# A change to a kernel

A Trainium2 kernel in raw Bass. Each change is traced through the code before it is run; then its result is given, and at the end why.

## The inputs

The reference program's inputs, by name, type and shape:

~~~text
L0_attn_x: float32 [8, 512, 128]
L0_ffn_weight: float32 [128, 128]
L1_attn_w_qkv: float32 [3072, 128]
L1_attn_w_out: float32 [128, 1024]
L1_attn_b_out: float32 [128]
L1_attn_ln_g: float32 [64]
L1_attn_ln_b: float32 [64]
L1_attn_w1: float32 [16, 64]
L1_attn_b1: float32 [16]
L1_attn_w2: float32 [1, 16]
L1_attn_b2: float32 [1]
L1_ffn_attn_norm_w: float32 [128]
L1_ffn_ffn_norm_w: float32 [128]
L1_ffn_wq: float32 [128, 128]
L1_ffn_wk: float32 [32, 128]
L1_ffn_wv: float32 [32, 128]
L1_ffn_wo: float32 [128, 128]
L1_ffn_gate_w: float32 [8, 128]
L1_ffn_expert_w: float32 [8, 128, 128]
~~~

## The kernel

This version passes the check below. Parts that the changes do not touch are left out, as marked.

~~~python
import concourse.bass as bass
from concourse import mybir
from contextlib import ExitStack
FP32 = mybir.dt.float32
BF16 = mybir.dt.bfloat16
ALU = mybir.AluOpType
ACT = mybir.ActivationFunctionType
AX = mybir.AxisListType
B, S, D = 8, 512, 128
R = 4
SEG = 64
TILES = B * R
CT = 8
CHUNKS = TILES // CT
# ... lines 15 to 21 stand in the diff
VW = 32
QT = S // 128
SLOTS = 6
# ... lines 25 to 33 left out
class Phase:
    def __init__(self, nc, ctx, tag=""):
        self.nc, self.ctx, self.tag, self.all_sems = nc, ctx, tag, []
    def sb(self, name, shape, dt=FP32):
        return self.ctx.enter_context(self.nc.sbuf_tensor(self.tag + name, shape, dt))
    def ps(self, name, shape, dt=FP32):
        return self.ctx.enter_context(self.nc.psum_tensor(self.tag + name, shape, dt))
    def sem(self, name):
        self.all_sems.append(self.nc.alloc_semaphore(name=self.tag + name))
        return self.all_sems[-1]
# ... lines 44 to 46 left out
    def sems(self, names):
        return {n: self.sem(n) for n in names.split()}
def dilated_and_ternary_phase(nc, top, dram):
    with ExitStack() as ctx:
        ph = Phase(nc, ctx, "a_")
        sm = ph.sems(
            "loaded_first loaded zeroed ones eps ident_bf "
            "tern_abs tern_scale tern_steps tern_low tern_full part1 rest1 part2 parts parts_psum parts_out "
            "mean_w mean_w_out centred_psum centred "
            "s1_stats s1_mv s1_std s1_rstd s1_norm s1_n s1_nT_psum s1_nT s1_scores s1_E s1_sum s1_sq s1_O s1_ostats s1_omv "
            "s1_var s1_ostd s1_orstd s1_x s1_shift "
# ... lines 58 to 61 left out
        chunks = range(CHUNKS)
# ... lines 63 to 92 left out
        scale = ph.sb("scale", [128, 1])
# ... lines 94 to 98 left out
        done = [c + 1 for c in chunks]
        per_tile = lambda a: a.rearrange("p (t o) -> p t o", o=1).broadcast_to([128, CT, D])
        FIRST = (("ident", top.ident), ("ffn_weight", w), ("hadamard", top.hadamard), ("centre", top.centre))
# ... lines 102 to 115 stand in the diff
                    for t in range(CT):
                        last = nc.vector.bn_stats(st[s][c][:, t, :], src(t))
                    last.then_inc(sm[s + "stats"], 1)
# ... lines 119 to 122 left out
                def ternary_weights():
                    dve.wait_ge(sm["loaded_first"], 16 * len(FIRST))
                    nc.vector.tensor_copy(top.ident_bf[:, :], top.ident[:, :]).then_inc(sm["ident_bf"], 1)
# ... lines 126 to 139 left out
                    nc.vector.tensor_tensor(w[:, :], pos[:, :], low[:, :], ALU.subtract).then_inc(sm["tern_full"], 1)
# ... lines 141 to 143 left out
                    nc.vector.tensor_tensor(rest[:, :], w[:, :], part[:, 0, :], ALU.subtract).then_inc(sm["rest1"], 1)
# ... lines 145 to 149 left out
                def mean_weights():
                    dve.wait_ge(sm["loaded"], 16 * len(OTHERS))
                    nc.vector.tensor_reduce(
                        top.w_qmeanT[:, :], top.w_qkvT[:, 0:HEADS * DH].rearrange("p (h d) -> p d h", h=HEADS),
                        AX.X, ALU.add).then_inc(sm["mean_w"], 1)
# ... lines 155 to 157 left out
                def weights_home():
                    dve.wait_ge(sm["parts_psum"], 1)
# ... lines 160 to 172 stand in the diff
                def norm1(c):
                    dve.wait_ge(sm["s1_std"], done[c])
                    nc.vector.reciprocal(rs1[c][:, :], std1[c][:, :]).then_inc(sm["s1_rstd"], 1)
# ... lines 176 to 179 left out
                def sums(c):
                    dve.wait_ge(sm["s1_E"], done[c])
                    nc.vector.tensor_reduce(den[c][:, :], expS[c][:, :, :], AX.X, ALU.add).then_inc(sm["s1_sum"], 1)
# ... lines 183 to 193 left out
                def add1(c):
                    dve.wait_ge(sm["s1_ostd"], done[c])
                    nc.vector.reciprocal(ors1[c][:, :], ostd1[c][:, :]).then_inc(sm["s1_orstd"], 1)
# ... lines 197 to 262 left out
                def stats3(c):
# ... lines 264 to 270 left out
                    nc.vector.tensor_scalar(small3[c][:, :], mv["s3_"][c][:, :, 1], LN_EPS, LN_EPS * LN_EPS,
                                            ALU.mult, ALU.add).then_inc(sm["s3_small"], 1)
                def norm3(c):
                    dve.wait_ge(sm["s3_std"], done[c])
                    nc.vector.reciprocal(rs3[c][:, :], std3[c][:, :]).then_inc(sm["s3_rstd"], 1)
# ... lines 276 to 282 left out
                def qnorm(c):
                    dve.wait_ge(sm["s3_qstd"], done[c])
                    nc.vector.reciprocal(qrs[c][:, :], qstd[c][:, :]).then_inc(sm["s3_qrstd"], 1)
# ... lines 286 to 289 left out
                def score(c):
# ... lines 291 to 295 left out
                    nc.vector.tensor_reduce(dots[c], weighed[c], AX.X, ALU.add).then_inc(sm["s3_sum"], 1)
# ... lines 297 to 305 left out
                clamp(1); qnorm(0); clamp(2); clamp(3); ostats2(1); ostats2(2)
                add2(1); add2(2); score(0); stats3(1); norm3(0); ostats2(3)
# ... lines 308 to 314 stand in the diff
                    act.wait_ge(sm[ready], done[c])
                    nc.scalar.activation(out[c][:, :], src, ACT.Sqrt, bias=bias).then_inc(sm[s], 1)
# ... lines 317 to 329 left out
                def exponential(c):
                    act.wait_ge(sm["zeroed"], done[c])
                    act.wait_ge(sm["s1_scores"], done[c])
                    for a in range(2):
                        seg = slice(SEG * a, SEG * a + SEG)
                        last = nc.scalar.activation(expS[c][seg, :, seg], PS[c][seg, :, seg], ACT.Exp,
                                                    scale=float(D) ** -0.5)
# ... lines 337 to 382 left out
            def _(pool):
                def ones_row(c):
                    pool.wait_ge(sm["s2_q"], done[c])
                    pool.wait_ge(sm["ones"], done[c])
                    nc.gpsimd.memset(HT[c][DH:DH + 1, :], 1.0).then_inc(sm["ones"], 1)
                def normalise3(c):
                    pool.wait_ge(sm["s3_rstd"], done[c])
                    pool.wait_ge(sm["s1_O"], done[c])
                    pool.wait_ge(sm["ones"], 1 + CHUNKS)
                    for t in range(CT):
                        last = nc.gpsimd.tensor_scalar(n[c][:, t, :], X[c][:, t, :], mv["s3_"][c][:, t, 0:1],
                                                       rs3[c][:, t:t + 1], ALU.subtract, ALU.mult)
                    last.then_inc(sm["s3_n"], 1)
                nc.gpsimd.memset(top.eps_rms[:, :], RMS_EPS)
                nc.gpsimd.memset(top.eps[:, :], LN_EPS).then_inc(sm["eps"], 1)
                for c in chunks:
                    nc.gpsimd.memset(expS[c][:, :, :], 0.0).then_inc(sm["zeroed"], 1)
                nc.gpsimd.memset(top.ones_bf[:, :], 1.0).then_inc(sm["ones"], 1)
                ones_row(0); ones_row(1); ones_row(2); ones_row(3); normalise3(0); normalise3(1)
                normalise3(2); normalise3(3)
            @block.tensor
            def _(pe):
# ... lines 405 to 408 left out
                def mm(out, lhsT, rhs, start=True, stop=True):
                    return nc.tensor.matmul(out, lhsT, rhs, start=start, stop=stop)
# ... lines 411 to 446 left out
                def turned_weights():
# ... lines 448 to 451 left out
                    mm(centred, top.centre[:, :], top.w_qmeanT[:, :]).then_inc(sm["centred_psum"], 1)
# ... lines 453 to 463 left out
                def means(c):
# ... lines 465 to 472 left out
                def gate(c):
                    pe.wait_ge(sm["s3_H"], done[c])
                    pe.wait_ge(sm["ones"], done[c] + 1)
# ... lines 476 to 485 left out
                turned_z(3); gate(2); gate(3)
        ph.close()
def gated_attention_phase(nc, top, dram):
# ... lines 489 to 511 stand in the diff
        QK = ph.sb("QK", [128, HEADS // 2, 2, B * TOP_K])
        V = ph.sb("V", [128, NQ, HEADS * DH])
# ... lines 514 to 522 left out
        OT = [ph.sb(f"OT{Q}", [128, HEADS // 2, 128]) for Q in range(NQ)]
        P0 = ph.ps("P0", [128, 4, 512])
        P1 = ph.ps("P1", [128, 4, 512])
# ... lines 526 to 599 stand in the diff
                dve.wait_ge(sm["v_psum"], 1)
                nc.vector.tensor_copy(V[:, :, :], P1[:, :, :].rearrange("p (Q a) n -> p Q (a n)", a=2))\
                    .then_inc(sm["v_out"], 1)
# ... lines 603 to 606 left out
                nc.vector.tensor_copy(ya[:, :], P0[0:B, 1, 0:D]).then_inc(sm["yu_copy"], 1)
                dve.wait_ge(sm["yu_copy"], 1)
                nc.vector.tensor_tensor(yu[:, :], ya[:, :], top.b_out[:, :], ALU.add).then_inc(sm["yu"], 1)
                nc.vector.tensor_tensor(dY[:, :], P0[0:B, 1, D:2 * D], ya[:, :], ALU.subtract).then_inc(sm["dy"], 1)
                for Q in range(NQ):
                    dve.wait_ge(sm["dots_psum"], Q + 1)
                    dots = (P0, P1)[Q][:, :, :].rearrange("p a (h k) -> p (a h) k", k=128)
                    for j in range(2):
                        rows = slice(32 * j, 32 * j + 32)
                        last = nc.vector.tensor_copy(diag[Q][rows, :, :], dots[rows, :, rows])
                    last.then_inc(sm["diag_d"], 1)
                for Q in range(NQ):
# ... lines 619 to 624 left out
                    nc.vector.tensor_tensor(diag[Q][:, :, :], diag[Q][:, :, :], bcast(dmax[Q][:, :], TOP_K),
                                            ALU.subtract).then_inc(sm["centred"], 1)
                for Q in range(NQ):
                    dve.wait_ge(sm["probs"], Q + 1)
                    nc.vector.tensor_reduce(dsum[Q][:, :], diag[Q][:, :, :], AX.X, ALU.add).then_inc(sm["dsum"], 1)
# ... lines 630 to 634 left out
                    nc.vector.reciprocal(dsum[Q][:, :], dsum[Q][:, :]).then_inc(sm["rden"], 1)
                    dve.wait_ge(sm["rden"], Q + 1)
                    nc.vector.tensor_tensor(diag[Q][:, :, :], diag[Q][:, :, :], bcast(dsum[Q][:, :], TOP_K),
                                            ALU.mult).then_inc(sm["probs_n"], 1)
                    dve.wait_ge(sm["probs_n"], Q + 1)
                    dve.wait_ge(sm["zeroed"], 1 + NQ)
                    for j in range(4):
                        rows = slice(32 * j, 32 * j + 32)
                        last = nc.vector.transpose(PT[Q][rows, :, rows], diag[Q][rows, :, :])
                    last.then_inc(sm["blocks"], 1)
                for Q in range(NQ):
# ... lines 646 to 649 left out
                for Q in range(NQ):
                    dve.wait_ge(sm["Y_psum"], Q + 1)
                    nc.vector.tensor_copy(top.Y[Q][:, :], (P0, P1)[Q][:, 2, 0:D])
# ... lines 653 to 660 stand in the diff
                for Q in range(NQ):
                    act.wait_ge(sm["dots_psum"], Q + 1)
                    dots = (P0, P1)[Q][:, :, :].rearrange("p a (h k) -> p (a h) k", k=128)
                    for j in range(2, 4):
                        rows = slice(32 * j, 32 * j + 32)
                        last = nc.scalar.activation(diag[Q][rows, :, :], dots[rows, :, rows], ACT.Copy)
                    last.then_inc(sm["diag_a"], 1)
                for Q in range(NQ):
                    act.wait_ge(sm["centred"], Q + 1)
                    nc.scalar.activation(em[Q][:, :], dmax[Q][:, :], ACT.Exp, scale=-float(DH) ** -0.5)
                    nc.scalar.activation(diag[Q][:, :, :], diag[Q][:, :, :], ACT.Exp, scale=float(DH) ** -0.5)\
                        .then_inc(sm["probs"], 1)
            @block.tensor
            def _(pe):
                def mm(out, lhsT, rhs, start=True, stop=True):
                    return nc.tensor.matmul(out, lhsT, rhs, start=start, stop=stop)
                def keep_busy(bank, times):
                    for _ in range(times):
                        mm(bank[0:64, 0:3 * D], top.ident_bf[:, 0:64], top.ternT[:, :, :])
                by_row = P1[0:B, 0, :].rearrange("b (p r) -> b r p", r=R)
                score = top.score[:, :].rearrange("p (b r) -> p r b", r=R)
# ... lines 682 to 718 stand in the diff
                            last = mm((P1, P0)[half][:, i, 256 * k:256 * k + 256], top.w_qkvT[:, w:w + 128],
                                      gq[:, :, :])
# ... lines 721 to 738 left out
                for Q in range(NQ):
# ... lines 740 to 744 left out
                    for h in range(HEADS):
                        rows = slice(DH * (h % 2), DH * (h % 2) + DH)
# ... lines 747 to 750 left out
                pe.wait_ge(sm["diag_d"], NQ)
                pe.wait_ge(sm["diag_a"], NQ)
                keep_busy(P1[:, 3, :], 24)
                for Q in range(NQ):
                    pe.wait_ge(sm["blocks"], Q + 1)
                    for h in range(HEADS):
                        rows = slice(DH * (h % 2), DH * (h % 2) + DH)
# ... lines 758 to 772 left out
def scores(nc, top, dst, c, k, f):
    rows = slice(64 * (k % 2), 64 * (k % 2) + SLOTS * HD4)
# ... lines 775 to 777 left out
        last = nc.tensor.matmul(dst[:, at:at + w], top.Qs[c][rows, h % 8, 128 * q:128 * q + 128],
                                top.Ks[c][rows, h // 4 % 2, 0:w], start=True, stop=True)
# ... lines 780 to 783 left out
        last = nc.vector.tensor_tensor_reduce(
            out=junk[:, at:at + w], in0=src[:, at:at + w], in1=top.wide_mask[:, 512 - w:512], scale=1.0,
            scalar=LOWEST, op0=ALU.add, op1=ALU.max, accum_out=top.mx[c][:, q, ORDER[k]:ORDER[k] + 1])
# ... lines 787 to 796 left out
def projection_phase(nc, top, dram):
    with ExitStack() as ctx:
        ph = Phase(nc, ctx, "c_")
        sm = ph.sems("rms_bias y_psum y_stats y_mv y_std y_rstd x y_shift shift x_stats x_mv std rstd norm a n4 aT_psum aT "
                     "q_psum k_psum v_psum q1 k1 qr kr q2 k2 q3 k3 v_ready zeroed ones")
# ... lines 802 to 824 left out
        with nc.Block() as block:
            @block.sync
            def _(sp):
                for n in batches:
                    c = n % 3
                    for slot, times, qpart, kpart in PAIRS:
                        sp.wait_ge(sm["q3"], n + 1)
                        sp.wait_ge(sm["k3"], n + 1)
                        sp.dma_start(dram["q_store"](n, slot, times), Qp[c][:, qpart:qpart + times, :])\
                            .then_inc(top.stored[n], 16)
                        sp.dma_start(dram["k_store"](n, slot, times),
                                     Kp[c][:, kpart:kpart + 1, :].broadcast_to([KVD, times, S]))\
                            .then_inc(top.stored[n], 16)
                    if n in (1, 2):
                        sp.wait_ge(sm["ones"], 2)
                        for u in two:
                            load_stack(sp, top, dram, n - 1, u)
            @block.gpsimd
            def _(pool):
                def normed(n):
                    pool.wait_ge(sm["norm"], n + 1)
                    for t in range(R):
                        last = nc.gpsimd.tensor_scalar(N4[:, R * n + t, :], X[:, R * n + t, :], x_mv[n][:, t, 0:1],
                                                       rs[n][:, 0, t:t + 1], ALU.subtract, ALU.mult)
                    last.then_inc(sm["n4"], 1)
                def third_parts(n):
                    pool.wait_ge(sm["k2"], n + 1)
                    nc.gpsimd.tensor_tensor(Kp[n % 3][:, 2, :], Kr[n % 2][:, :], Kp[n % 3][:, 1, :], ALU.subtract)\
                        .then_inc(sm["k3"], 1)
                    pool.wait_ge(sm["q2"], n + 1)
                    nc.gpsimd.tensor_tensor(Qp[n % 3][:, 2, :], Qr[n % 2][:, :], Qp[n % 3][:, 1, :], ALU.subtract)\
                        .then_inc(sm["q3"], 1)
                nc.gpsimd.memset(rms_bias[:, :], RMS_EPS * LN_EPS).then_inc(sm["rms_bias"], 1)
                for c in two:
                    nc.gpsimd.memset(top.Ks[c][:, :, :], -1.0).then_inc(sm["ones"], 1)
                nc.gpsimd.memset(top.V4[:, :, :, HD4:VW], 0.0).then_inc(sm["zeroed"], 1)
                pool.wait_ge(sm["zeroed"], 1)
                nc.gpsimd.memset(top.V4[:, :, :, HD4:HD4 + 1], 1.0).then_inc(sm["zeroed"], 1)
                for turn in TURNS:
                    if turn - 2 in batches:
                        third_parts(turn - 2)
                    if turn - 1 in batches:
                        normed(turn - 1)
            @block.vector
            def _(dve):
# ... lines 870 to 944 left out
            def _(act):
# ... lines 946 to 991 left out
            def _(pe):
                def mm(out, lhsT, rhs, start=True, stop=True):
                    return nc.tensor.matmul(out, lhsT, rhs, start=start, stop=stop)
                def keep_busy(n, times):
                    for _ in range(times):
                        mm(PK[n % 2][64:128, 0:3 * D], top.ident_bf[:, 0:64], top.ternT[:, :, :])
                def attended(n):
                    wait(pe, sm["x"], n - 1)
                    rows = slice(TOP_K * (n % 4), TOP_K * (n % 4) + TOP_K)
# ... lines 1001 to 1047 left out
by_batch = lambda a: a.rearrange("p (b n) t -> p b (n t)", b=2)
def choose(nc, dve, top, c, logits):
    sm, best, logit, index, pick = top.moe, top.best[c], top.logit[c], top.index[c], top.pick[c]
    dve.wait_ge(sm["rrms"], c + 1)
    dve.wait_ge(sm["logits"], c + 1)
    nc.vector.tensor_tensor(logit[:, :, :], logits, wide(top.rr[c][:, :], NE), ALU.mult).then_inc(sm["scale"], 1)
    dve.wait_ge(sm["scale"], c + 1)
    for t in range(CT):
        last = nc.vector.max(best[:, t, :], logit[:, t, :])
# ... lines 1057 to 1060 left out
        last = nc.vector.max_index(index[:, t, :], best[:, t, :], logit[:, t, :])
# ... lines 1062 to 1066 left out
        last = nc.vector.tensor_tensor(
            pick[:, j, :, :], wide(top.indexf[c][:, :, j], NE),
            top.iota[:, 0:NE].rearrange("p (o e) -> p o e", o=1).broadcast_to([128, CT, NE]), ALU.is_equal)
    last.then_inc(sm["pick1"], 1)
def weigh(nc, dve, top, c):
    sm, w, pick = top.moe, top.w[c], top.pick[c]
# ... lines 1073 to 1092 left out
        last = nc.tensor.transpose(PA[:, t, :], src[:, t, :], top.ident[:, :])
# ... lines 1094 to 1098 left out
        last = nc.tensor.matmul(PA[:, t, :], lhsT, top.wo4T[:, :], start=True, stop=True)
# ... lines 1100 to 1103 left out
        last = nc.tensor.matmul(logits[:, NE * t:NE * t + NE], top.oT[c][:, t // 4, 128 * (t % 4):128 * (t % 4) + 128],
                                top.gate_expT[:, 0:NE], start=True, stop=True)
# ... lines 1106 to 1110 left out
        last = nc.tensor.matmul(dst[:, a, :], tokens, top.gate_expT[:, NE + 512 * a:NE + 512 * a + 512], start=True, stop=True)
    return last
def causal_attention_phase(nc, top, dram):
    with ExitStack() as ctx:
        ph = Phase(nc, ctx, "d_")
        sm = ph.sems("part1 rest1 part2 rest2 parts mT_psum mT ST P masked PV O_sb O_T O_raw rden O_tok half_power")
# ... lines 1117 to 1120 left out
        rows_stored = [ph.sem(f"rows_stored{c}") for c in two]
        rows_in = [ph.sem(f"rows_in{c}") for c in two]
# ... lines 1123 to 1127 left out
        P = [ph.sb(f"P{k}", [128, 2, PAIRW]) for k in range(4)]
# ... lines 1129 to 1139 left out
        half = lambda a, n: slice(64 * a, 64 * a + n)
# ... lines 1141 to 1175 left out
        with nc.Block() as block:
            @block.sync
            def _(sp):
                def max_rows(n, m, c):
                    sp.wait_ge(sm["mT"], n + 1)
                    sp.dma_start(dram["m_store"](c), mT[c][:, :]).then_inc(rows_stored[c], 16)
                    sp.wait_ge(rows_stored[c], 16 * m + 16)
                    for a in two:
                        at = 64 * a + ROWS
                        sp.dma_start(Qs[c][at:at + 3, :, :], dram["m_load"](c, a))\
                            .then_inc(rows_in[c], 16)
                def step(n, m, c, more):
                    if more:
                        if n + 2 < B:
                            sp.wait_ge(sm["ST"], n * NT + NT // 2)
                            load_stack(sp, top, dram, n + 2, 0)
                        max_rows(n + 1, m if c == 0 else m + 1, 1 - c)
                        if n + 2 < B:
                            sp.wait_ge(sm["ST"], n * NT + NT)
                            load_stack(sp, top, dram, n + 2, 1)
                max_rows(0, 0, 0)
                steps(step)
# ... lines 1198 to 1356 left out
            def _(pe):
                def mm(out, lhsT, rhs, start=True, stop=True):
                    return nc.tensor.matmul(out, lhsT, rhs, start=start, stop=stop)
# ... lines 1360 to 1404 left out
                def rows(n, c):
# ... lines 1406 to 1446 left out
def experts_phase(nc, top, dram, out):
    with ExitStack() as ctx:
        ph = Phase(nc, ctx, "e_")
        sm = ph.sems("sq exp_psum scaled_d scaled_a halved summed total stats mv var dev rstd shift norm y y_own out stored")
        early = top.moe
        chunks = range(CHUNKS)
# ... lines 1453 to 1484 left out
        with nc.Block() as block:
            @block.sync
            def _(sp):
                for g in range(GROUPS):
                    sp.wait_ge(sm["out"], g + 1)
                    sp.dma_start(out[:, HALF * g:HALF * g + HALF, :], by_group(moe, g)).then_inc(sm["stored"], 16)
                sp.wait_ge(sm["stored"], 16 * GROUPS)
            @block.gpsimd
            def _(pool):
# ... lines 1494 to 1531 left out
            def _(dve):
# ... lines 1533 to 1596 left out
            def _(act):
# ... lines 1598 to 1620 left out
                for u in TURNS:
                    if 0 <= u < TILES:
# ... lines 1623 to 1627 left out
                        for e in range(PART):
                            last = nc.scalar.activation(T[u % 4][:, e, :], PE_[u % RING][:, e, :], ACT.Copy,
                                                        scale=comb[u // CT][:, u % CT, e:e + 1])
# ... lines 1631 to 1648 left out
            def _(pe):
                def mm(out_, lhsT, rhs, start=True, stop=True):
                    return nc.tensor.matmul(out_, lhsT, rhs, start=start, stop=stop)
                def attention_by_channel(c):
                    pe.wait_ge(early["scale"], c)
                    tokens_by_channel(nc, top, PA, O4[c]).then_inc(early["oT_psum"], 1)
                def h_by_channel(c):
                    pe.wait_ge(early["h"], c + 1)
                    tokens_by_channel(nc, top, PA, h[c]).then_inc(early["hT_psum"], 1)
                tokens = lambda c, t: hT[c][:, t // 4, 128 * (t % 4):128 * (t % 4) + 128]
                for u in TURNS:
                    if EARLY_TILES <= u < TILES:
                        if u >= RING:
                            pe.wait_ge(sm["scaled_d"], u - RING + 1)
                        expert_products(nc, top, PE_[u % RING].rearrange("p (a e) d -> p a (e d)", a=2),
                                        u // CT, u % CT).then_inc(sm["exp_psum"], 1)
                    for step, c in due(u, PE_STEPS):
                        if step == "attention_by_channel":
                            attention_by_channel(c)
                        if step == "project":
                            project(nc, pe, top, PA, c)
                        if step == "h_by_channel":
                            h_by_channel(c)
                        if step == "gate":
                            gate(nc, pe, top, PA[:, 0, :], c)
        ph.close()
def sandwich(nc, dram, out):
    with ExitStack() as ctx:
        top = Phase(nc, ctx)
        top.X = top.sb("X", [128, TILES, D])
        top.N3 = top.sb("N3", [128, TILES, D])
        top.N4 = top.N3
        top.V4 = top.sb("V4", [128, TILES, KV4, VW])
        top.shift = top.sb("shift", [128, TILES])
        top.O4 = top.sb("O4", [128, TILES, D])
        top.Qs = [top.sb(f"Qs{c}", [128, HEADS // 2, S], BF16) for c in range(2)]
        top.Ks = [top.sb(f"Ks{c}", [128, KV4 // 2, S], BF16) for c in range(2)]
        top.Qp = [top.sb(f"Qp{c}", [128, 3, S], BF16) for c in range(3)]
# ... lines 1687 to 1692 stand in the diff
        small = lambda name, *shape, dt=FP32: [top.sb(f"{name}{c}", [128, CT, *shape], dt) for c in range(CHUNKS)]
        top.sq, top.ms, top.rr = (small(name) for name in ("sq", "ms", "rr"))
        top.best, top.logit, top.index = small("best", 8), small("logit", NE), small("index", 8, dt=mybir.dt.uint32)
        top.indexf, top.comb = small("indexf", 2), small("comb", NE)
        top.pick = [top.sb(f"pick{c}", [128, 2, CT, NE]) for c in range(CHUNKS)]
        top.w = [top.sb(f"weights{c}", [128, 4, CT]) for c in range(CHUNKS)]
        top.stacks = [[top.sem(f"stacks{c}{u}") for u in range(2)] for c in range(2)]
        top.ident = top.sb("ident", [128, 128])
        top.ident_bf = top.sb("ident_bf", [128, 128], BF16)
        top.eps = top.sb("eps", [128, 1])
        top.eps_rms = top.sb("eps_rms", [128, 1])
        top.hadamard = top.sb("hadamard", [128, D])
        top.centre = top.sb("centre", [128, D])
        top.ternT = top.sb("ternT", [128, 3, D], BF16)
        top.w_qmeanT = top.sb("w_qmeanT", [128, DH])
        top.ln_gb = top.sb("ln_gb", [DH, 2])
        top.w1T = top.sb("w1T", [DH + 1, PROJ])
        top.w2 = top.sb("w2", [128, PROJ])
        top.b2 = top.sb("b2", [128, 1])
        top.score = top.sb("score", [128, TILES])
        top.w_qkvT = top.sb("w_qkvT", [128, 3 * HEADS * DH])
# ... lines 1714 to 1725 stand in the diff
                  top.w_outT[:, :, :].rearrange("p (n a) d -> p n (a d)", n=2)]
        top.scratch = top.oT[2]
        top.mx = [top.hadamard[:, 64 * c:64 * c + 64].rearrange("p (q h) -> p q h", q=QT) for c in range(2)]
        spare = spare[:, 2, :, :].bitcast(BF16).rearrange("p n (a t) -> p (n a) t", t=512)
        top.wide_mask, top.masked_S = spare[:, 0, :], [spare[:, 1 + k, :] for k in range(3)]
        top.selT = [top.sb(f"selT{Q}", [128, S]) for Q in range(2)]
        top.Y = [top.sb(f"Y{Q}", [128, D]) for Q in range(2)]
        top.yU = [top.sb(f"yU{Q}", [128, D]) for Q in range(2)]
        top.qkv4T = top.sb("qkv4T", [128, D + 2 * KVD])
        top.wq4T, top.wk4T, top.wv4T = (top.qkv4T[:, 0:D], top.qkv4T[:, D:D + KVD], top.qkv4T[:, D + KVD:D + 2 * KVD])
        top.wo4T = top.sb("wo4T", [128, D])
        top.gate_expT = top.sb("gate_expT", [128, NE + NE * D])
        top.norm_w = top.sb("norm_w", [128, 2])
        top.mask_f = top.sb("mask_f", [128, 128])
        top.mask_bf = top.sb("mask_bf", [128, 128], BF16)
# ... lines 1741 to 1743 left out
        top.pT = [top.ps(f"pT{k}", [128, 2, 512]) for k in range(2)]
        causal_attention_phase(nc, top, dram)
        experts_phase(nc, top, dram, out)
def kernel(**inputs):
# ... lines 1748 to 1757 left out
    arrays = {
# ... lines 1759 to 1770 left out
        "qkv4T": np.concatenate([by_channel(a["L1_ffn_wq"]), by_channel(a["L1_ffn_wk"]), a["L1_ffn_wv"]]).T,
        "wo4T": a["L1_ffn_wo"].T,
# ... lines 1773 to 1782 stand in the diff
    dram, send = {}, {}
    for name, v in arrays.items():
        send[f"in_{name}_dram"] = np.ascontiguousarray(v)
        dram[name] = nc.dram_tensor(f"in_{name}_dram", v.shape, mybir.dt.from_np(v.dtype), kind="ExternalInput").ap()
# ... lines 1787 to 1792 stand in the diff
        return lambda b, slot, n: stack[b, slot:slot + n].rearrange("j d h t -> (d h) j t")
    dram["q_load"], dram["k_load"] = stack_load(q_stack), stack_load(k_stack)
# ... lines 1795 to 1801 left out
~~~

## The check

Each version is built for the chip and then run in the instruction-level simulator with its race detector on. The run must end, and the outputs must be finite and agree with the reference within bounds. A version can fail by a data race, a semaphore race, a deadlock, NaN or inf, wrong values, a read of memory that it has not written, or a refusal by the build. The simulator fills memory that was never written with NaN and refuses most reads of bytes that still belong to an earlier tile.

## Change 1, to the kernel above

~~~diff
--- before.py
+++ after.py
@@ -15,7 +15,6 @@
 DH, HEADS = 64, 16
 PROJ = 16
 TOP_K = 32
-NSEL = 2 * TOP_K + 2
 LOWEST = -3e38
 HD4, KV4, NE = 8, 4, 8
 KVD = KV4 * HD4
@@ -102,14 +101,17 @@
         OTHERS = (("w_qkvT", top.w_qkvT), ("ln_gb", top.ln_gb), ("w1T", top.w1T), ("w2", top.w2),
                   ("b2", top.b2), ("w_outT", top.w_outT), ("qkv4T", top.qkv4T), ("wo4T", top.wo4T),
                   ("gate_expT", top.gate_expT), ("norm_w", top.norm_w), ("b_out", top.b_out), ("iota", top.iota),
-                  ("iota_col", top.iota_col), ("batch_rows", top.batch_rows), ("first_row", top.first_row),
-                  ("lower", top.lower_f), ("mask", top.mask_f))
+                  ("batch_rows", top.batch_rows), ("first_row", top.first_row), ("mask", top.mask_f))
         with nc.Block() as block:
             @block.sync
             def _(sp):
                 for loads, sem in ((FIRST, "loaded_first"), (OTHERS, "loaded")):
                     for name, dst in loads:
                         sp.dma_start(dst[:], dram[name]).then_inc(sm[sem], 16)
+                for c in chunks:
+                    sp.wait_ge(sm["s3_n"], done[c])
+                    sp.dma_start(dram["rows_store"](c), n[c].rearrange("p (b r) d -> p b (r d)", r=R))\
+                        .then_inc(top.rows_stored, 16)
             @block.vector
             def _(dve):
                 def moments(src, c, s):
@@ -160,13 +162,6 @@
                     dve.wait_ge(sm["centred_psum"], 1)
                     nc.vector.tensor_copy(top.ternT[:, :, :], partsT).then_inc(sm["parts_out"], 1)
                     nc.vector.tensor_copy(top.w_qmeanT[:, :], centred).then_inc(sm["centred"], 1)
-                def other_weights():
-                    nc.vector.tensor_copy(top.lower[:, :], top.lower_f[:, :])
-                    nc.vector.tensor_copy(top.mask_bf[:, :], top.mask_f[:, :])
-                    nc.vector.tensor_copy(top.batch_rows_bf[:, :, :], top.batch_rows[:, :, :])
-                    nc.vector.tensor_scalar(top.qkv4T[:, :], top.qkv4T[:, :], top.norm_w[:, 0:1], None, ALU.mult)
-                    nc.vector.tensor_scalar(top.gate_expT[:, :], top.gate_expT[:, :], top.norm_w[:, 1:2], None,
-                                            ALU.mult)
                 def stats1(c):
                     dve.wait_ge(x_in[c], 16)
                     moments(lambda t: X[c][:, t, :], c, "s1_")
@@ -308,7 +303,6 @@
                 norm3(1); qstats(1); add2(3); qnorm(1); stats3(2); stats3(3)
                 qstats(2); norm3(2); norm3(3); qnorm(2); qstats(3); qnorm(3)
                 score(1); score(2); score(3)
-                other_weights()
             @block.scalar
             def _(act):
                 def root(out, src, ready, s, c, bias):
@@ -489,23 +483,30 @@
     with ExitStack() as ctx:
         ph = Phase(nc, ctx, "b_")
         sm = ph.sems(
-            "scores_psum scores_row top8 replaced mask_row zeroed tok_psum tok mask_bf exp_gate gate_den gate rank_psum rank_sub "
-            "rank rank_rows_psum rank_rows rank_wide selT plain sel gather_psum nonsel bars gathered "
+            "scores_psum scores_row top8 index8 replaced zeroed one tables tables2 index_f wide_index place_psum rows place_out "
+            "exp_gate gate_den gate wide_gate gate_psum gate_col weights selT total_psum others gather_psum gq bars gathered "
             "qk_psum qk_out qk_out_a v_psum v_out c_psum c_out yuc_psum yu_copy yu dy "
             "dots_psum diag_d diag_a dmax dmax0 centred probs em dsum den rden probs_n blocks "
             "O_psum O_out Y_psum Y")
         NQ = TILES // 16
         SC = [ph.sb(f"SC{j}", [B, S]) for j in range(3)]
-        top8 = ph.sb("top8", [B, 8])
-        mask_row = ph.sb("mask_row", [B, S])
-        tok = ph.sb("tok", [128, R, B])
-        mask_bf = ph.sb("mask_bf", [128, R, B], BF16)
-        egate = ph.sb("egate", [128, R, B])
-        gden = ph.sb("gden", [128, R, B])
-        gate = ph.sb("gate", [128, R, B])
-        rank = ph.sb("rank", [128, R, B])
-        rank_rows = ph.sb("rank_rows", [B, S], BF16)
-        SEL = ph.sb("SEL", [128, TILES, NSEL])
+        top8 = ph.sb("top8", [B, TOP_K])
+        index8 = ph.sb("index8", [B, TOP_K], mybir.dt.uint32)
+        index_f = ph.sb("index_f", [B, TOP_K])
+        egate = ph.sb("egate", [B, TOP_K])
+        gden = ph.sb("gden", [B, TOP_K])
+        gate = ph.sb("gate", [B, TOP_K])
+        wide_index = ph.sb("wide_index", [B, B, TOP_K])
+        wide_gate = ph.sb("wide_gate", [B, B, TOP_K])
+        one = ph.sb("one", [128, 2])
+        tables = ph.sb("tables", [128, S + NQ])
+        row_at = ph.sb("row_at", [128, NQ], mybir.dt.uint32)
+        token = ph.sb("token", [128, NQ])
+        gate_col = ph.sb("gate_col", [128, NQ])
+        rows_in = [ph.sem(f"rows_in{Q}") for Q in range(NQ)]
+        G = [ph.sb(f"G{Q}", [128, D]) for Q in range(NQ)]
+        weights = [ph.sb(f"weights{Q}", [128, 2 * D + 4]) for Q in range(NQ)]
+        others = ph.sb("others", [128, B])
         gq = ph.sb("gq", [128, B, TOP_K])
         gv = ph.sb("gv", [128, B, TOP_K])
         means = ph.sb("means", [128, 2, B])
@@ -526,74 +527,82 @@
         HALF = HEADS // 4
         place = lambda h: h % 2 * (HEADS // 2) + h // 2
         bcast = lambda a, n: a.rearrange("p (t o) -> p t o", o=1).broadcast_to([128, a.shape[1], n])
+        by_batch = lambda a: a.rearrange("b (o j) -> b o j", o=1).broadcast_to([B, B, TOP_K])
+        own = top.batch_rows[:, :, :].rearrange("b Q (c j) -> b (Q c) j", j=TOP_K)
         with nc.Block() as block:
+            @block.sync
+            def _(sp):
+                sp.dma_start(tables[:, :], dram["tables"]).then_inc(sm["tables"], 16)
+                for Q in range(NQ):
+                    sp.dma_start(weights[Q][:, D:2 * D + 4], dram["ident_less"]).then_inc(sm["tables2"], 16)
             @block.gpsimd
             def _(pool):
-                nc.gpsimd.memset(SEL[:, :, NSEL - 1:NSEL], 1.0).then_inc(sm["zeroed"], 1)
+                nc.gpsimd.memset(one[:, :], 1.0).then_inc(sm["one"], 1)
                 for Q in range(NQ):
                     nc.gpsimd.memset(PT[Q][:, :, :], 0.0).then_inc(sm["zeroed"], 1)
+                pool.wait_ge(top.rows_stored, 16 * CHUNKS)
+                pool.wait_ge(sm["rows"], 1)
+                for Q in range(NQ):
+                    nc.gpsimd.indirect_dma_start(G[Q][:, :], None, dram["rows"],
+                                                 bass.IndirectOffsetOnAxis(ap=row_at[:, Q:Q + 1], axis=0))\
+                        .then_inc(rows_in[Q], 16)
             @block.vector
             def _(dve):
                 dve.wait_ge(sm["scores_psum"], 1)
                 nc.vector.tensor_copy(SC[0][:, :], P1[0:B, 0, :]).then_inc(sm["scores_row"], 1)
                 dve.wait_ge(sm["scores_row"], 1)
                 for t in range(TOP_K // 8):
-                    src = SC[0] if t == 0 else SC[1 + (t - 1) % 2]
+                    src, best = SC[t % 3], slice(8 * t, 8 * t + 8)
                     if t:
                         dve.wait_ge(sm["replaced"], t)
-                    nc.vector.max(top8[:, :], src[:, :]).then_inc(sm["top8"], 1)
+                    nc.vector.max(top8[:, best], src[:, :]).then_inc(sm["top8"], 1)
                     dve.wait_ge(sm["top8"], t + 1)
-                    nc.vector.match_replace(SC[1 + t % 2][:, :], top8[:, :], src[:, :], LOWEST)\
-                        .then_inc(sm["replaced"], 1)
-                dve.wait_ge(sm["replaced"], TOP_K // 8)
-                nc.vector.tensor_tensor(mask_row[:, :], SC[0][:, :], SC[1 + (TOP_K // 8 - 1) % 2][:, :],
-                                        ALU.not_equal).then_inc(sm["mask_row"], 1)
-                dve.wait_ge(sm["tok_psum"], 1)
-                nc.vector.tensor_copy(mask_bf[:, :, :], P0[:, 0, 0:R * B].rearrange("p (r b) -> p r b", r=R))\
-                    .then_inc(sm["mask_bf"], 1)
-                nc.vector.tensor_copy(tok[:, :, :], P0[:, 0, 0:R * B].rearrange("p (r b) -> p r b", r=R))\
-                    .then_inc(sm["tok"], 1)
+                    nc.vector.max_index(index8[:, best], top8[:, best], src[:, :]).then_inc(sm["index8"], 1)
+                    if t < TOP_K // 8 - 1:
+                        nc.vector.match_replace(SC[(t + 1) % 3][:, :], top8[:, best], src[:, :], LOWEST)\
+                            .then_inc(sm["replaced"], 1)
+                dve.wait_ge(sm["index8"], TOP_K // 8)
+                nc.vector.tensor_copy(index_f[:, :], index8[:, :]).then_inc(sm["index_f"], 1)
+                dve.wait_ge(sm["index_f"], 1)
+                nc.vector.tensor_tensor(wide_index[:, :, :], by_batch(index_f[:, :]), own, ALU.mult)\
+                    .then_inc(sm["wide_index"], 1)
+                dve.wait_ge(sm["tables"], 16)
+                dve.wait_ge(sm["place_psum"], 1)
+                nc.vector.tensor_tensor(row_at[:, :], P0[:, 2, 0:NQ], tables[:, S:S + NQ], ALU.add).then_inc(sm["rows"], 1)
+                nc.vector.tensor_copy(token[:, :], P0[:, 2, 0:NQ]).then_inc(sm["place_out"], 1)
                 dve.wait_ge(sm["exp_gate"], 1)
-                nc.vector.tensor_scalar(gden[:, :, :], egate[:, :, :], 1.0, None, ALU.add).then_inc(sm["gate_den"], 1)
+                nc.vector.tensor_scalar(gden[:, :], egate[:, :], 1.0, None, ALU.add).then_inc(sm["gate_den"], 1)
                 dve.wait_ge(sm["gate_den"], 1)
-                nc.vector.reciprocal(gate[:, :, :], gden[:, :, :]).then_inc(sm["gate"], 1)
-                dve.wait_ge(sm["rank_psum"], 1)
-                dve.wait_ge(sm["tok"], 1)
-                nc.vector.scalar_tensor_tensor(
-                    out=rank[:, :, :], in0=P1[:, 0, 0:R * B].rearrange("p (r b) -> p r b", r=R), scalar=float(TOP_K),
-                    in1=tok[:, :, :], op0=ALU.subtract, op1=ALU.mult).then_inc(sm["rank_sub"], 1)
-                dve.wait_ge(sm["rank_sub"], 1)
-                nc.vector.tensor_scalar(rank[:, :, :], rank[:, :, :], float(TOP_K), None, ALU.add)\
-                    .then_inc(sm["rank"], 1)
-                dve.wait_ge(sm["rank"], 1)
-                sel4 = SEL[:, :, :].rearrange("p (b r) j -> p b r j", b=B)
-                rank4 = rank[:, :, :].rearrange("p r (b o) -> p b r o", o=1).broadcast_to([128, B, R, TOP_K + 1])
-                gate4 = gate[:, :, :].rearrange("p r (b o) -> p b r o", o=1).broadcast_to([128, B, R, TOP_K])
-                for b in range(B):
-                    nc.vector.tensor_tensor(
-                        sel4[:, b, :, TOP_K:2 * TOP_K + 1], rank4[:, b, :, :],
-                        top.iota[:, 0:TOP_K + 1].rearrange("p (o j) -> p o j", o=1).broadcast_to([128, R, TOP_K + 1]),
-                        ALU.is_equal).then_inc(sm["plain"], 1)
+                nc.vector.reciprocal(gate[:, :], gden[:, :]).then_inc(sm["gate"], 1)
                 dve.wait_ge(sm["gate"], 1)
-                for b in range(B):
-                    dve.wait_ge(sm["plain"], b + 1)
-                    nc.vector.tensor_tensor(sel4[:, b, :, 0:TOP_K], sel4[:, b, :, TOP_K:2 * TOP_K],
-                                            gate4[:, b, :, :], ALU.mult).then_inc(sm["sel"], 1)
-                dve.wait_ge(sm["rank_rows_psum"], 1)
-                nc.vector.tensor_copy(rank_rows[:, :], P1[0:B, 1, :]).then_inc(sm["rank_rows"], 1)
-                dve.wait_ge(sm["rank_wide"], 1)
-                for Q in range(NQ):
-                    nc.vector.tensor_scalar(top.selT[Q][:, :], P1[:, 2 + Q, :], top.iota_col[:, :], None,
+                nc.vector.tensor_tensor(wide_gate[:, :, :], by_batch(gate[:, :]), own, ALU.mult).then_inc(sm["wide_gate"], 1)
+                dve.wait_ge(sm["gate_psum"], 1)
+                nc.vector.tensor_copy(gate_col[:, :], P0[:, 2, NQ:2 * NQ]).then_inc(sm["gate_col"], 1)
+                dve.wait_ge(sm["gate_col"], 1)
+                for Q in range(NQ):
+                    nc.vector.tensor_scalar(weights[Q][:, 0:D], top.ident[:, :], gate_col[:, Q:Q + 1], None, ALU.mult)\
+                        .then_inc(sm["weights"], 1)
+                dve.wait_ge(sm["place_out"], 1)
+                for Q in range(NQ):
+                    nc.vector.tensor_scalar(top.selT[Q][:, :], tables[:, 0:S], token[:, Q:Q + 1], None,
                                             ALU.is_equal).then_inc(sm["selT"], 1)
+                nc.vector.tensor_copy(top.mask_bf[:, :], top.mask_f[:, :])
+                nc.vector.tensor_scalar(top.qkv4T[:, :], top.qkv4T[:, :], top.norm_w[:, 0:1], None, ALU.mult)
+                dve.wait_ge(sm["total_psum"], 1)
+                nc.vector.tensor_scalar(means[:, 0, :], P1[:, 1, 0:B], 1.0 / S, None, ALU.mult)
+                nc.vector.tensor_scalar(others[:, :], P1[:, 1, 0:B], 1.0 / (S - TOP_K), None, ALU.mult)                    .then_inc(sm["others"], 1)
                 dve.wait_ge(sm["gather_psum"], 1)
-                G = P0[:, 0:2, :].rearrange("p a (b j) -> p (a b) j", j=128)
-                nc.vector.tensor_scalar(means[:, 0, :], G[:, :, NSEL - 1], 1.0 / S, None, ALU.mult)
-                nc.vector.tensor_scalar(means[:, 1, :], G[:, :, NSEL - 2], 1.0 / (S - TOP_K), None, ALU.mult)\
-                    .then_inc(sm["bars"], 1)
-                nc.vector.tensor_copy(gq[:, :, :], G[:, :, 0:TOP_K])
+                nc.vector.tensor_copy(gq[:, :, :], P0[:, 0:NQ, 0:D].rearrange("p Q (c j) -> p Q c j", j=TOP_K)).then_inc(sm["gq"], 1)
+                dve.wait_ge(sm["others"], 1)
+                nc.vector.tensor_tensor(means[:, 1, :].rearrange("p (Q c) -> p Q c", Q=NQ), P0[:, 0:NQ, 2 * D:2 * D + 4],
+                                        others[:, :].rearrange("p (Q c) -> p Q c", Q=NQ), ALU.add).then_inc(sm["bars"], 1)
                 dve.wait_ge(sm["bars"], 1)
-                nc.vector.tensor_tensor(gv[:, :, :], G[:, :, TOP_K:2 * TOP_K], bcast(means[:, 1, :], TOP_K),
-                                        ALU.subtract).then_inc(sm["gathered"], 1)
+                for Q in range(NQ):
+                    last = nc.vector.tensor_tensor(gv[:, 4 * Q:4 * Q + 4, :],
+                                                   P0[:, Q, D:2 * D].rearrange("p (c j) -> p c j", j=TOP_K),
+                                                   bcast(means[:, 1, 4 * Q:4 * Q + 4], TOP_K), ALU.subtract)
+                last.then_inc(sm["gathered"], 1)
+                nc.vector.tensor_scalar(top.gate_expT[:, :], top.gate_expT[:, :], top.norm_w[:, 1:2], None, ALU.mult)
                 dve.wait_ge(sm["qk_psum"], 1)
                 nc.vector.tensor_copy(QK[:, 0:HALF, :, :], P1[:, :, :].rearrange("p i (k t) -> p i k t", k=2))\
                     .then_inc(sm["qk_out"], 1)
@@ -653,8 +662,8 @@
                     nc.vector.tensor_copy(top.yU[Q][:, :], (P0, P1)[Q][:, 2, D:2 * D]).then_inc(sm["Y"], 1)
             @block.scalar
             def _(act):
-                nc.scalar.activation(egate[:, :, :], top.score[:, :].rearrange("p (b r) -> p r b", r=R), ACT.Exp,
-                                     scale=-1.0).then_inc(sm["exp_gate"], 1)
+                act.wait_ge(sm["top8"], TOP_K // 8)
+                nc.scalar.activation(egate[:, :], top8[:, :], ACT.Exp, scale=-1.0).then_inc(sm["exp_gate"], 1)
                 act.wait_ge(sm["qk_psum"], 2)
                 nc.scalar.activation(QK[:, HALF:, :, :], P0[:, :, :].rearrange("p i (k t) -> p i k t", k=2), ACT.Copy)\
                     .then_inc(sm["qk_out_a"], 1)
@@ -682,37 +691,31 @@
                 for r in range(R):
                     last = nc.tensor.transpose(by_row[:, r, :], score[:, r, :], top.ident[:, :])
                 last.then_inc(sm["scores_psum"], 1)
-                pe.wait_ge(sm["mask_row"], 1)
-                by_r = mask_row[:, :].rearrange("b (p r) -> b r p", r=R)
-                for r in range(R):
-                    last = nc.tensor.transpose(P0[:, 0, r * B:r * B + B], by_r[:, r, :], top.ident[0:B, 0:B])
-                last.then_inc(sm["tok_psum"], 1)
-                pe.wait_ge(sm["mask_bf"], 1)
-                mm(P1[:, 0, 0:R * B], top.lower[:, :], mask_bf[:, :, :], True, False)
-                for r in range(1, R):
-                    for r2 in range(r):
-                        last = mm(P1[:, 0, r * B:r * B + B], top.ones_bf[:, :], mask_bf[:, r2, :], False,
-                                  r == R - 1 and r2 == r - 1)
-                last.then_inc(sm["rank_psum"], 1)
-                pe.wait_ge(sm["rank"], 1)
-                for r in range(R):
-                    last = nc.tensor.transpose(P1[0:B, 1, 128 * r:128 * r + 128], rank[:, r, :], top.ident[:, :])
-                last.then_inc(sm["rank_rows_psum"], 1)
-                pe.wait_ge(sm["tok"], 1)
-                pe.wait_ge(sm["zeroed"], 1)
+                pe.wait_ge(sm["one"], 1)
                 for b in range(B):
-                    pe.wait_ge(sm["sel"], b + 1)
                     for r in range(R):
-                        last = mm(P0[:, b // 4, 128 * (b % 4):128 * (b % 4) + NSEL], top.N3[:, R * b + r, :],
-                                  SEL[:, R * b + r, :], r == 0, r == R - 1)
+                        last = mm(P1[:, 1, b:b + 1], top.N3[:, R * b + r, :], one[:, 0:1], r == 0, r == R - 1)
+                last.then_inc(sm["total_psum"], 1)
+                keep_busy(P0[:, 3, :], 4)
+                pe.wait_ge(sm["wide_index"], 1)
+                for Q in range(NQ):
+                    last = mm(P0[:, 2, Q:Q + 1], wide_index[:, 4 * Q:4 * Q + 4, :], one[0:B, 0:1])
+                last.then_inc(sm["place_psum"], 1)
+                pe.wait_ge(sm["wide_gate"], 1)
+                for Q in range(NQ):
+                    last = mm(P0[:, 2, NQ + Q:NQ + Q + 1], wide_gate[:, 4 * Q:4 * Q + 4, :], one[0:B, 0:1])
+                last.then_inc(sm["gate_psum"], 1)
+                keep_busy(P0[:, 3, :], 10)
+                pe.wait_ge(sm["weights"], NQ)
+                pe.wait_ge(sm["tables2"], 16 * NQ)
+                for Q in range(NQ):
+                    pe.wait_ge(rows_in[Q], 16)
+                    last = mm(P0[:, Q, 0:2 * D + 4], G[Q][:, :], weights[Q][:, :])
                 last.then_inc(sm["gather_psum"], 1)
-                pe.wait_ge(sm["rank_rows"], 1)
-                for Q in range(NQ):
-                    last = mm(P1[:, 2 + Q, :], top.batch_rows_bf[:, Q, :], rank_rows[:, :])
-                last.then_inc(sm["rank_wide"], 1)
-                pe.wait_ge(sm["gathered"], 1)
-                pe.wait_ge(sm["selT"], NQ)
+                pe.wait_ge(sm["gq"], 1)
                 for half in range(2):
+                    if half:
+                        pe.wait_ge(sm["gathered"], 1)
                     for i in range(HALF):
                         for k in range(2):
                             w = k * HEADS * DH + (half * HALF + i) * 128
@@ -1687,6 +1690,7 @@
         top.Kp = [top.sb(f"Kp{c}", [KVD, 3, S], BF16) for c in range(3)]
         top.half_power = top.sb("half_power", [128, CT])
         top.scores = top.sems("mask_wide S S_max")
+        top.rows_stored = top.sem("rows_stored")
         top.stored = [top.sem(f"stored{n}") for n in range(B)]
         top.moe = top.sems("oT_psum oT proj h squared sq ms rrms hT_psum hT logits scale best diff index picks pick1 ediff wden "
                            "w1 w2 comb0 comb0b comb")
@@ -1714,12 +1718,8 @@
         top.w_outT = top.sb("w_outT", [128, HEADS // 2, D])
         top.b_out = top.sb("b_out", [B, D])
         top.iota = top.sb("iota", [128, TOP_K + 1])
-        top.iota_col = top.sb("iota_col", [128, 1])
         top.batch_rows = top.sb("batch_rows", [B, 2, 128])
-        top.batch_rows_bf = top.sb("batch_rows_bf", [B, 2, 128], BF16)
         top.first_row = top.sb("first_row", [128, 128])
-        top.lower_f = top.sb("lower_f", [128, 128])
-        top.lower = top.sb("lower", [128, 128], BF16)
         top.ones_bf = top.sb("ones_bf", [128, 128], BF16)
         spare = top.w_qkvT[:, :].rearrange("p (k n t) -> p k n t", k=3, n=2)
         top.oT = [spare[:, 0, :, :], spare[:, 1, :, :], spare[:, 2, :, :],
@@ -1773,10 +1773,12 @@
         "gate_expT": np.concatenate([a["L1_ffn_gate_w"], a["L1_ffn_expert_w"].reshape(NE * D, D)]).T,
         "norm_w": np.stack([a["L1_ffn_attn_norm_w"], a["L1_ffn_ffn_norm_w"]], axis=1),
         "iota": np.tile(np.arange(TOP_K + 1, dtype=np.float32), (128, 1)),
-        "iota_col": (np.arange(128) % TOP_K).astype(np.float32).reshape(128, 1),
+        "tables": np.concatenate([np.tile(np.arange(S, dtype=np.float32), (128, 1)),
+                                  np.float32(S) * (np.arange(128)[:, None] // TOP_K + [0, 4]) + 0.25], axis=1).astype(np.float32),
+        "ident_less": np.concatenate([np.eye(128), (np.arange(128)[:, None] // TOP_K == np.arange(4)) * (-1.0 / (S - TOP_K))],
+                                     axis=1).astype(np.float32),
         "batch_rows": (np.arange(B)[:, None] == np.arange(2 * 128)[None] // TOP_K).astype(np.float32).reshape(B, 2, 128),
         "first_row": np.repeat((np.arange(128) % TOP_K == 0).astype(np.float32)[:, None], 128, axis=1),
-        "lower": np.triu(np.ones((128, 128), np.float32), 1),
         "mask": np.triu(np.full((128, 128), -1e30, np.float32), 1),
     }
     nc = bacc.Bacc("TRN2", target_bir_lowering=False, num_devices=1)
@@ -1787,6 +1789,9 @@
     q_stack = nc.dram_tensor("q_stack", (B, SLOTS, HD4, HEADS, S), BF16, kind="Internal").ap()
     k_stack = nc.dram_tensor("k_stack", (B, SLOTS, HD4, KV4, S), BF16, kind="Internal").ap()
     m_rows = nc.dram_tensor("m_rows", (2, 3, 2, HEADS // 2, S), BF16, kind="Internal").ap()
+    n3_rows = nc.dram_tensor("n3_rows", (B * S, D), FP32, kind="Internal").ap()
+    dram["rows"] = n3_rows
+    dram["rows_store"] = lambda c: n3_rows[CT * 128 * c:CT * 128 * c + CT * 128].rearrange("(b p r) d -> p b (r d)", p=128, r=R)
     def stack_load(stack):
         return lambda b, head, n: stack[bass.ds(b, 1), :, :, head:head + n, :].rearrange("o j d h t -> (o j d) h t")
     def stack_store(stack):
~~~

### Trace

1. Hunks in order.
   - Constants: `NSEL` goes.
   - Phase a loads: `iota_col` and `lower` leave `OTHERS`. Sync gains four stores of `n[c]` to DRAM `n3_rows`, on `top.rows_stored`.
   - Phase a vector: `other_weights` goes, both definition and call.
   - Phase b sems and buffers: a new list. `SEL`, `mask_row` and `rank*` are replaced by `index8`, `wide_index`, `tables`, `row_at`, `G`, `weights` and others.
   - Phase b body: a new sync stream, the pool stream with an indirect gather, and vector work on `SC`, P0 bank 2, P1 bank 1 and P0 banks 0 and 1.
   - Scalar: `egate` now comes from `top8`.
   - Tensor: totals, place, gate and gather products replace the rank chain.
   - Top: `rows_stored` is added; `iota_col`, `lower`, `lower_f` and `batch_rows_bf` go.
   - Inputs: `tables` and `ident_less` arrive. The internal tensor `n3_rows` is (4096, 128).

2. Row store. Chunk c covers rows 1024c to 1024c+1023, viewed as `(b p r) d -> p b (r d)` with p=128, r=4, b=2. The source `n[c]` is [128, 8, 128], viewed as p, 2, 512. Shapes match, and token row = 512b + 4p + r. Each store waits `s3_n` ≥ c+1. Pool waits `rows_stored` ≥ 16*4 = 64, the whole total of the four DMAs. The Trainium skill's DMA page says only the full count means that the data landed; sharing is harmless here because every DMA must contribute all 16. The later overwrite of N4 (the same tile as N3) is by pool, which has passed this wait.

3. Removed weights. `mask_bf`, `qkv4T` and `gate_expT` are still produced, on the phase b vector stream. Phase a already waits `loaded` ≥ 16*len(OTHERS), and the length shrinks along with the list. `lower` and `batch_rows_bf` were read only by removed products in the printed code.

4. Top-32 loop, t=0..3. Sources are SC0, SC1, SC2, SC0; replacement targets are SC1, SC2, SC0, and none at t=3. At t=2 SC0 is overwritten. Its readers at t=0 end with the `match_replace` that gives `replaced`=1, awaited at t=1, with `max_index` ahead of it on the FIFO vector queue. `replaced` reaches 3 and the last wait is for 3. `index8` reaches 4 and the wait is for 4. `top8` reaches 4, which also releases scalar. Each `best` slice is separate: 0:8, 8:16, 16:24, 24:32.

5. Place product. `own[b,c,j]` is 1 for b==c. `wide_index[:, 4Q:4Q+4, :]` is an 8 x 128 stationary operand and `one[0:8, 0:1]` the moving one, so the result at partition m is the index for batch 4Q+m//32. `tables[:, 512:514]` adds 512*(m//32 + 0 or 4) + 0.25. The largest value is 511+3584+0.25 = 4095.25, whose whole part is in range for 4096 rows whether conversion truncates or rounds. `tables` is 514 wide on both sides of its DMA.

6. Could PE write the gate columns in P0 bank 2 while vector reads the place columns? PE waits `wide_gate`, which vector raises after `row_at` and `token` in its FIFO. Closed. `gate_col` is read before `weights`, and PE waits `weights` ≥ 2. `keep_busy` uses bank 3 only, in between.

7. Totals. PE writes P1 bank 1 while vector may read P1 bank 0: different banks. The eight groups run one after another, and each `start` clears bits, not finished data. `total_psum` precedes the vector read. Half 0 of QK overwrites P1 after `gq`, which follows `means` and `others` in the vector queue.

8. Gather product. `G[Q]` is [128,128] and `weights[Q]` is [128,260]; the output of 260 fp32 is 1040 B, within a 2048 B bank. `ident_less` is 128+4 = 132 columns, matching D:2D+4. The waits are `tables2` ≥ 32 from two DMAs, and `rows_in[Q]` ≥ 16 each. The result columns give gated rows, plain rows and minus the selected sum over 480; adding total/480 gives the unselected mean. P0 is rewritten by half 1 only after `gathered`. The gather product's values agree with the old meaning.

9. Removed increments. Before, pool raised `zeroed` once for the `SEL` memset and once per `PT[Q]`: 1+2 = 3. Now the first memset is `memset(one[:, :], 1.0).then_inc(sm["one"], 1)`, and only the two `PT` memsets raise `zeroed`. Its final value is 2. PE's old `wait_ge(sm["zeroed"], 1)` is gone and it now waits `one` ≥ 1, so PE is served.

10. Does another reader of `zeroed` remain in phase b? Vector still has, before the block transposes, `dve.wait_ge(sm["probs_n"], Q + 1)` followed by `dve.wait_ge(sm["zeroed"], 1 + NQ)`. NQ = 32//16 = 2, so it wants 3. No hunk changes that line; the vector hunk ends well above it and the next begins after it. Could another increment supply the third? The pool stream of phase b is entirely in the hunk and contains no other, and the printed vector, scalar and PE streams do not raise it. The old sum of exactly 3 matches the old wait. Phase c's `zeroed` is another semaphore, made by its own `ph.sems`.

11. Consequence at Q=0. Vector stops before its first `transpose`, so `blocks` stays 0. PE passes `diag_d`/`diag_a` and its 24 filler products, then sits on `wait_ge(sm["blocks"], 1)`. `probs_n` was already reached, and with no third increment of `zeroed` nothing later can release vector. Pool's stream has ended after its two indirect DMAs.

12. Earlier failures? Space: `SEL` alone returns 32*66*4 = 8448 B per partition; `tables` 2056, `weights` 2080, `G` 1024 and the two wide tiles 2048 sum to 7208 B, with other removals besides, so there is no growth. The new names used through `sm` are all in the sems list. Indirect DMA is issued from GpSimd, which the skill names as its engine. No pool instruction touches PSUM.

13. Weighing. The gather's data path, bank use and DMA counts hold on the printed lines. The unchanged `1 + NQ` wait against two increments is certain on every schedule, and no race is seen ahead of it. The forecast is a hang in phase b, at vector's first block-transpose wait.

Verdict before the run: it deadlocks (chance of passing: 3 in 100).

### Result

The version deadlocked.

~~~text
DeadlockException: Deadlock detected!
simulate(): machine quiescent with 48 timeline(s) still parked — deadlock:
  core 0 I-1739: parked on SemWait { wait: SyncWait { sync_type: semaphore, id: 145, ant_name: Some("b_zeroed"), wait_mode: sem_ge_imm, wait_value: Some(3), wait_reg: None }, receive_overhead_ns: 7 }
  core 0 I-1960: parked on SemWait { wait: SyncWait { sync_type: semaphore, id: 191, ant_name: Some("b_blocks"), wait_mode: sem_ge_imm, wait_value: Some(1), wait_reg: None }, receive_overhead_ns: 29 }
[cut]
~~~

## Trying a fix

Steps 9 to 11 found this fault: b_zeroed is parked at wait value 3, which is `1 + NQ`, while the two PT memsets bring it only to 2; b_blocks at 1 waits behind it. The wait must ask for NQ. The rest of the message is cut.

~~~diff
--- before.py
+++ after.py
@@ -647,5 +647,5 @@
                                             ALU.mult).then_inc(sm["probs_n"], 1)
                     dve.wait_ge(sm["probs_n"], Q + 1)
-                    dve.wait_ge(sm["zeroed"], 1 + NQ)
+                    dve.wait_ge(sm["zeroed"], NQ)
                     for j in range(4):
                         rows = slice(32 * j, 32 * j + 32)
~~~

Both increments of b_zeroed come from the PT memsets at the head of the pool stream, ahead of its waits, so a wait for NQ = 2 is met and still covers both tiles before the transposes. No buffer or other count moves. The first run reached this wait without a race reported, so the gather and selection likely hold; what remains is a fault in later phases or wrong values that the hang hid. Chance of passing: 85 in 100.

The patched version passed the check.

The run confirms that both `PT` memsets meet the new wait, and the rest of the check passes; the patched version was not run on a chip. The patch cures the fault, keeps each transpose behind its cleared tile and gives up nothing of the change. "The wait must ask for NQ" is too strong: a third increment of `zeroed` in the pool stream would also have met the old wait.

## Why change 1 failed

The deciding rule comes from the code: a wait's value must not exceed the sum of the increments left on that semaphore. Before the change, the `SEL` memset supplied the increment that the `1` in `1 + NQ` counted.

A chip would hang too. The arithmetic does not depend on the simulator, and the Trainium skill's page on debugging hangs lists unsatisfiable semaphore waits among the usual causes. The chip was not run.

The trace in hindsight. The forecast of a hang was right. Steps 9 and 10 decided it and hold, and step 11 named the second parked wait.

The recounts hold as well: `rows_stored` 64, a largest row value of 4095.25, 260 columns in 1040 B, and 7208 B of the new tiles counted against 8448 B for `SEL`.

Step 10's claim about the vector, scalar and PE streams, and step 3's about `lower`, rest partly on left-out lines. The message settles the former for `zeroed`. The patched version differs from the failing one only in this wait, so its pass leaves the new data path, gather and bank use without objection in the simulator; the chip was not run.

To carry over. When a change removes an instruction or moves its `then_inc` to another semaphore, recount the increments left on the old semaphore and compare the total with every remaining wait on it, including waits far outside the changed hunks.
